# Two graph network layers with attention, scatter-add, gather and normalisation

A Trainium2 kernel in Tile, and a series of changes to it. Each change is traced through the code, then its result is given.

The edges are cut into tiles of 128 and groups of 14 tiles, and each group works on a window of 128 node rows. In the first layer the Vector engine builds one-hot and duplicate-merging matrices, the PE multiplies them with the window's features into PSUM, and the Pool queue scatter-adds the merged rows into two DRAM tables. A middle pass sums the tables four blocks at a time, normalises each head, writes up to five blocks of normalised rows to `x1d` and the projection of every block to `pd`. The second layer gathers `pd` rows by source, adds a window term, applies Relu, aggregates per window and stores to `out`. PE, ACT, DVE and SP keep the order of the code, `Side` queues interleave the small pieces step by step, and tracked dependencies and slot releases supply the waits.

## The inputs

The reference program's inputs, by name, type and shape:

~~~text
x: float32 [12500, 256]
src: int32 [200000]
dst: int32 [200000]
edge_weight: float32 [200000]
L0_gnn_W: float32 [2, 4, 256, 32]
L0_gnn_b: float32 [2, 4, 32]
L0_gnn_att: float32 [1, 4, 64]
L0_gnn_scale: float32 [2, 4, 32]
L0_gnn_offset: float32 [2, 4, 32]
L1_gnn_W_msg: float32 [512, 256]
L1_gnn_b_msg: float32 [256]
L1_gnn_W_upd: float32 [512, 256]
L1_gnn_b_upd: float32 [256]
L1_gnn_gamma: float32 [256]
L1_gnn_beta: float32 [256]
~~~

## The kernel

This version passes the check below. Parts that the changes do not touch are left out, as marked.

~~~python
from collections import defaultdict, deque
from contextlib import ExitStack
import concourse.bass as bass
import concourse.tile as tile
from concourse import mybir
from concourse._compat import with_exitstack
import concourse._compat as _compat
def _warn_once_fixed(msg, *args, **kwargs):
    kwargs.pop("level", None)
_compat.warn_once_per_call_stack = _warn_once_fixed
_compat.log.warn_once_per_call_stack = _warn_once_fixed
FT = mybir.dt.float32
FR = mybir.dt.float32r
BF = mybir.dt.bfloat16
I32 = mybir.dt.int32
AF = mybir.ActivationFunctionType
OP = mybir.AluOpType
AX = mybir.AxisListType
P = 128
D = 256
HD = 128
H = 4
GT = 14
NTAB = 2
SUP = (3, 3, 3, 3, 2)
KS = max(SUP)
LEAD = 10
BB = 4
EPS_H = 1e-9
EPS_N = 1e-5
class Side:
    def __init__(self):
        self.due = defaultdict(deque)
        self.step = None
    def add(self, step, *pieces):
        for f in pieces:
            if f is not None:
                self.due[step].append(f)
    def begin(self, step):
        for k in sorted(k for k in self.due if k < step):
            self.run(k)
        self.step = step
    def pump(self):
        q = self.due.get(self.step)
        if q:
            q.popleft()()
    def run(self, step):
        q = self.due.pop(step, None)
        while q:
            q.popleft()()
    def end(self):
        self.run(self.step)
    def drain(self):
        for k in sorted(self.due):
            self.run(k)
@with_exitstack
def kernel_body(
    ctx: ExitStack,
    tc: tile.TileContext,
    x: bass.AP,
# ... lines 61 to 75 left out
):
    nc = tc.nc
    N = x.shape[0]
    E = src.shape[0]
    NB = -(-N // P)
    NT = -(-E // P)
    GE = GT * P
    NG = -(-E // GE)
    ROWS = NB * P
    ntile = [min(GT, NT - g * GT) for g in range(NG)]
    def nrows(t):
        return min(P, E - t * P)
    eng = mybir.EngineType
    fast = ctx.enter_context(ExitStack())
    fast.enter_context(tc.manual_schedule(engines={eng.PE, eng.Activation, eng.DVE, eng.SP}))
    sync_dep = mybir.DependencyInfo(mybir.DependencyClass.Sync, mybir.DependencyReason.DATA)
    consts = ctx.enter_context(tc.tile_pool(name="consts", bufs=1))
    dram = ctx.enter_context(tc.tile_pool(name="dram", bufs=1, space=bass.MemoryType.DRAM))
    tabs = [dram.tile([ROWS + KS * P, D], FT, name=f"tab{i}") for i in range(NTAB)]
    x1d = dram.tile([ROWS, D], FT, name="x1d")
    pd = dram.tile([ROWS, D], FT, name="pd")
    def bcast_row(ap1d, n):
        return ap1d.rearrange("(o n) -> o n", o=1).to_broadcast([P, n])
    NCH = -(-NT // P)
    srcf = consts.tile([P, NT], FT, name="srcf")
    rel = consts.tile([P, NT], FT, name="rel")
    srci = srcf.bitcast(I32)
    basei = consts.tile([1, NG], I32, name="basei")
    baseB = consts.tile([P, NG], FT, name="baseB")
    baseP = consts.tile([P, NG], FT, name="baseP")
    dcol = consts.tile([P, NG], FT, name="dcol")
    yx = consts.tile([P, NB, D], FT, name="yx")
    atts = consts.tile([P, NB, H], FT, name="atts")
    dpj = consts.tile([P, P], FT, name="dpj")
    ident = consts.tile([P, P], FT, name="ident")
    tri = consts.tile([P, KS * P], FT, name="tri")
    iotac = consts.tile([P, P], FT, name="iotac")
    pcol = consts.tile([P, 1], FT, name="pcol")
    dumpc = consts.tile([P, KS], FT, name="dumpc")
    ones = consts.tile([P, P], FT, name="ones")
    epsh = consts.tile([P, 1], FT, name="epsh")
    epsn = consts.tile([P, 1], FT, name="epsn")
    nc.gpsimd.iota(dpj, pattern=[[-1, P]], base=0, channel_multiplier=1,
                   allow_small_or_imprecise_dtypes=True)
    nc.gpsimd.iota(iotac, pattern=[[1, P]], base=0, channel_multiplier=0,
                   allow_small_or_imprecise_dtypes=True)
    nc.gpsimd.iota(pcol, pattern=[[0, 1]], base=0, channel_multiplier=1,
                   allow_small_or_imprecise_dtypes=True)
    nc.gpsimd.iota(dumpc, pattern=[[P, KS]], base=ROWS, channel_multiplier=1,
                   allow_small_or_imprecise_dtypes=True)
    nc.vector.memset(ones, 1.0)
# ... lines 127 to 131 left out
    w0s = consts.tile([P, 2, 8, 32], FT, name="w0s")
    b0b = consts.tile([P, D], FT, name="b0b")
    atb = consts.tile([P, 2, H, 32], FT, name="atb")
    scb = consts.tile([P, D], FT, name="scb")
    ofb = consts.tile([P, D], FT, name="ofb")
    wmc = consts.tile([P, 2, D], FT, name="wmc")
    wmr = []
    mvs = consts.tile([P, NB, 2], FT, name="mvs")
    rsd = consts.tile([P, NB], FT, name="rsd")
    nmr = consts.tile([P, NB], FT, name="nmr")
    def load_l0_consts():
        w0v = w0.rearrange("o h (c p) k -> p c (o h) k", p=P)
        for c in range(2):
            nc.scalar.dma_start(w0s[:, c], w0v[:, c])
        nc.scalar.dma_start(b0b, bcast_row(b0.rearrange("o h k -> (o h k)"), D))
        for o in range(2):
            nc.scalar.dma_start(atb[:, o], att[0:1, :, o * 32:(o + 1) * 32].to_broadcast([P, H, 32]))
        nc.scalar.dma_start(scb, bcast_row(sc0.rearrange("o h k -> (o h k)"), D))
        nc.scalar.dma_start(ofb, bcast_row(of0.rearrange("o h k -> (o h k)"), D))
    def base_reg(g):
        return nc.sync.value_load(basei[0:1, g:g + 1], min_val=0, max_val=N - P)
    with ExitStack() as l0:
        dcp = l0.enter_context(tc.tile_pool(name="dcp", bufs=1))
        meta = l0.enter_context(tc.tile_pool(name="meta", bufs=2))
        xin = l0.enter_context(tc.tile_pool(name="xin", bufs=3))
        feat = l0.enter_context(tc.tile_pool(name="feat", bufs=2))
        oh = l0.enter_context(tc.tile_pool(name="oh", bufs=2))
        msgp = l0.enter_context(tc.tile_pool(name="msgp", bufs=5))
        ps = l0.enter_context(tc.tile_pool(name="ps0", bufs=2, space=bass.MemoryType.PSUM))
        adjc = dcp.tile([P, NT], FT, name="adjc")
        zero = consts.tile([P, 4, D], FT, name="zero", tag="zw").rearrange("p c n -> p (c n)")
        nc.gpsimd.memset(zero, 0.0)
        brow = dcp.tile([1, NG], I32, name="brow")
        bf = dcp.tile([1, NG], FT, name="bf")
        topc = dcp.tile([1, NG], FT, name="topc")
        nc.gpsimd.iota(topc, pattern=[[P, NG]], base=0, channel_multiplier=0,
                       allow_small_or_imprecise_dtypes=True)
        if NG > 1:
# ... lines 170 to 173 left out
        if NG > 2:
            nc.vector.tensor_scalar(bf[:, 1:NG - 1], brow[:, 1:NG - 1], float(N - P), None, op0=OP.min)
            nc.vector.tensor_tensor(bf[:, 1:NG - 1], bf[:, 1:NG - 1], topc[:, 1:NG - 1], op=OP.min)
        nc.vector.memset(bf[:, NG - 1:NG], float(N - P))
        nc.vector.tensor_copy(basei, bf)
        raw = {}
        def meta_span(c):
            t0 = c * P
            nt = min(P, NT - t0)
            return t0, nt, min(nt, E // P - t0)
        def meta_load(c):
            t0, nt, full = meta_span(c)
            raw[c] = []
            for i, ap in enumerate((src, dst, ew)):
                r = meta.tile([P, P], ap.dtype, name=f"mr{i}")
                if full < nt:
                    nc.vector.memset(r[:nt], 0)
                if full:
                    nc.sync.dma_start(r[:full], ap[t0 * P:(t0 + full) * P].rearrange("(r q) -> r q", q=P))
                if full < nt:
                    nc.sync.dma_start(r[full:nt, :E % P],
                                      ap[(t0 + full) * P:E].rearrange("(o q) -> o q", o=1))
                raw[c].append(r)
        def meta_part(c, i):
            t0, nt, full = meta_span(c)
            f = r = raw[c][i]
            if i < 2:
                f = meta.tile([P, P], FT, name=f"mf{i}", bufs=1)
                nc.vector.tensor_copy(f[:nt], r[:nt])
            pt = ps.tile([P, 512], FT, name="tp")
            nc.tensor.transpose(pt[:, :nt], f[:nt], ident[:nt, :nt])
            nc.scalar.copy((srcf, rel, adjc)[i][:, t0:t0 + nt], pt[:, :nt])
        def rel_group(g):
            sl = slice(g * GT, g * GT + ntile[g])
            nc.vector.tensor_scalar(rel[:, sl], rel[:, sl], baseB[:, g:g + 1], None, op0=OP.subtract)
        xw = {}
        xb = {}
        G = {}
        def load_group(g):
            if g < NG:
                b = base_reg(g) if g else 0
                xw[g] = xin.tile([P, D], FT, name="xw")
                nc.sync.dma_start(xw[g], x[bass.ds(b, P), :])
            if g < NB:
                xb[g] = xin.tile([P, D], FT, name="xb")
                n = min(P, N - g * P)
                if n < P:
                    nc.vector.memset(xb[g], 0.0)
                nc.sync.dma_start(xb[g][:n], x[g * P:g * P + n, :])
        def feat_tasks(g):
            ww, bb = g < NG, g < NB
            o0, o1 = (0 if bb else 1), (2 if ww else 1)
            lo, hi = o0 * HD, o1 * HD
            st = {}
            def flat(t):
                return t.rearrange("p o k -> p (o k)")[:, lo:hi]
            def heads(t):
                return t[:, o0:o1].rearrange("p o (h k) -> p (o h) k", h=H)
            def transposes():
                tp = ps.tile([P, 512], FT, name="tp")
# ... lines 234 to 239 left out
                xT = feat.tile([P, 4, P], FT, name="xT")
                a, z = (0 if ww else 2), (4 if bb else 2)
                nc.scalar.copy(xT[:, a:z].rearrange("p c q -> p (c q)"), tp[:, a * P:z * P])
                st["xT"] = xT
            def offsets():
                nc.vector.tensor_tensor(yx[:, g, :], xb[g], ofb, op=OP.add)
            def project():
                fp = ps.tile([P, D], FT, name="fp", bufs=1)
                for o in range(o0, o1):
                    for c in range(2):
                        nc.tensor.matmul(
                            fp[:, o * HD:(o + 1) * HD], st["xT"][:, (2 + c) if o == 0 else c, :],
                            w0s[:, c, o * 4:(o + 1) * 4, :].rearrange("p a k -> p (a k)"),
                            start=(c == 0), stop=(c == 1))
                st["fp"] = fp
            def bias():
                R = feat.tile([P, 2, HD], FT, name="R")
                nc.vector.tensor_tensor(flat(R), st["fp"][:, lo:hi], b0b[:, lo:hi], op=OP.add)
                nc.scalar.activation(flat(R), flat(R), AF.Relu)
                st["R"] = R
            def att_mult():
                tm = feat.tile([P, 2, HD], FT, name="tm", bufs=1)
                nc.vector.tensor_tensor(flat(tm), flat(st["R"]),
                                        atb.rearrange("p o h k -> p (o h k)")[:, lo:hi], op=OP.mult)
                st["tm"] = tm
            def att_sum():
                st["a"] = feat.tile([P, 2 * H], FT, name="a")
                nc.vector.tensor_reduce(st["a"][:, o0 * H:o1 * H], heads(st["tm"]), AX.X, OP.add)
            def mean_sum():
                st["m"] = feat.tile([P, 2 * H], FT, name="m")
                nc.vector.tensor_reduce(st["m"][:, o0 * H:o1 * H], heads(st["R"]), AX.X, OP.add)
            def mean():
                m = st["m"][:, o0 * H:o1 * H]
                nc.vector.tensor_single_scalar(m, m, 1.0 / 32, op=OP.mult)
            def leaky_n():
                st["an"] = feat.tile([P, H], FT, name="an")
                a = st["a"][:, H:2 * H]
                nc.vector.scalar_tensor_tensor(st["an"], a, 0.2, a, op0=OP.mult, op1=OP.max)
            def leaky_s():
                a = st["a"][:, 0:H]
                nc.vector.scalar_tensor_tensor(atts[:, g, :], a, 0.2, a, op0=OP.mult, op1=OP.max)
            def centre():
                F = feat.tile([P, 3, HD], FT, name="F", bufs=3)
# ... lines 283 to 286 left out
                if bb:
                    st["q"] = feat.tile([P, HD], FT, name="q", bufs=1)
                    nc.scalar.activation(st["q"], F[:, 0], AF.Square)
            def attend():
                F = st["F"]
                nc.vector.tensor_tensor(F[:, 2].rearrange("p (h k) -> p h k", h=H),
                                        F[:, 1].rearrange("p (h k) -> p h k", h=H),
                                        st["an"][:, :, None].to_broadcast([P, H, 32]), op=OP.mult)
            def var():
                v = st["v"] = feat.tile([P, H], FT, name="v")
                nc.vector.tensor_reduce(v, st["q"].rearrange("p (h k) -> p h k", h=H), AX.X, OP.add)
                nc.scalar.activation(v, v, AF.Sqrt, bias=epsh, scale=1.0 / 32)
            def rstd():
                nc.vector.reciprocal(st["v"], st["v"])
            def norm():
                c = st["F"][:, 0].rearrange("p (h k) -> p h k", h=H)
                nc.vector.tensor_tensor(c, c, st["v"][:, :, None].to_broadcast([P, H, 32]), op=OP.mult)
            def scale():
                c = st["F"][:, 0]
                nc.vector.tensor_tensor(c, c, scb[:, 0:HD], op=OP.mult)
            def put():
                nc.vector.tensor_tensor(yx[:, g, 0:HD], yx[:, g, 0:HD], st["F"][:, 0], op=OP.add)
            def add(work, s):
                w = lambda f: f if ww else None
                k = lambda f: f if bb else None
                work.add(s - 9, transposes)
                work.add(s - 7, project)
                work.add(s - 5, bias, k(offsets))
                work.add(s - 4, att_mult, mean_sum, w(lambda: rel_group(g)))
                work.add(s - 3, att_sum, mean, centre)
                work.add(s - 2, w(leaky_n), k(leaky_s), w(attend), k(var))
                work.add(s - 1, k(rstd), k(norm), k(scale), k(put))
            return add
        def zero_table(i, engine, step):
            n = ROWS + KS * P
            tv = tabs[i].rearrange("(p r) w -> p (r w)", p=P)
            w = (n // P) * D
            return [lambda k=k, z=min(step, w - k): engine.dma_start(tv[:, k:k + z], zero[:, :z])
                    for k in range(0, w, step)]
        load_group(0)
        meta_load(0)
        load_l0_consts()
        for f in zero_table(0, nc.scalar, 4 * D):
            f()
        for i in range(3):
            meta_part(0, i)
        bp = ps.tile([P, D], FT, name="fp", bufs=1)
# ... lines 334 to 342 left out
        for g in range(NG):
            j = k = 0
            first[g] = len(steps)
            while j < ntile[g]:
                n = min(SUP[k], ntile[g] - j)
                steps.append((g, j, n))
                j, k = j + n, k + 1
        last = len(steps)
        def load_proj():
            wmr.append(consts.tile([P, 4, D], FT, name="wms", tag="zw"))
            nc.sync.dma_start(wmr[0], wm.rearrange("(c p) n -> p c n", p=P))
        def centre_proj():
            cs = ps.tile([P, 512], FT, name="tp")[:, :D]
            for c in range(2):
                nc.tensor.matmul(cs, ones, wmr[0][:, c, :], start=(c == 0), stop=(c == 1))
            for c in range(2):
                nc.vector.scalar_tensor_tensor(wmc[:, c, :], cs, -1.0 / D, wmr[0][:, c, :],
                                               op0=OP.mult, op1=OP.add)
        off = [P * i * (i + 1) // 2 for i in range(KS + 1)]
        st = {}
        rps = {}
        inflight = [[] for _ in range(NTAB)]
        def widths(s):
            g, j, n = steps[s]
            return [nrows(g * GT + j + i) for i in range(n)]
        def stage_row(s):
            g, j, n = steps[s]
            e0 = (g * GT + j) * P
            w = min(n * P, E - e0)
            rp = oh.tile([P, KS * P], I32, name="rp", bufs=3)
            nc.sync.dma_start(rp[:, :w], bcast_row(src[e0:e0 + w], w))
            rps[s] = rp
        def stage_sl(s):
            g, j, n = steps[s]
            t0 = g * GT + j
            w = widths(s)
            rp = rps.pop(s)
            o = oh.tile([P, KS, P], FT, name="o")
            sl = oh.tile([P, off[KS]], FT, name="sl")
            cn = oh.tile([P, KS], FT, name="cn")
            ix = oh.tile([P, KS], I32, name="ix", bufs=4)
            for i in reversed(range(n)):
                t, r, c = t0 + i, w[i], i * P + w[i]
                m0 = (KS - 1 - i) * P
                nc.vector.tensor_scalar(o[:r, i], iotac[:r], rel[:r, t:t + 1], adjc[:r, t:t + 1],
                                        op0=OP.is_equal, op1=OP.mult)
                work.pump()
                nc.vector.scalar_tensor_tensor(sl[:r, off[i]:off[i] + c], rp[:r, :c], srcf[:r, t:t + 1],
                                               tri[:r, m0:m0 + c], op0=OP.is_equal, op1=OP.mult,
                                               accum_out=cn[:r, i:i + 1])
                work.pump()
            parts = [(P, 0, n)] if w[-1] == P else [(P, 0, n - 1), (w[-1], n - 1, n)]
            for r, a, z in parts:
                if z > a:
                    nc.vector.scalar_tensor_tensor(cn[:r, a:z], cn[:r, a:z], 1.5, dumpc[:r, a:z],
                                                   op0=OP.is_gt, op1=OP.mult)
                    work.pump()
                    nc.vector.tensor_tensor(ix[:r, a:z], cn[:r, a:z], srcf[:r, t0 + a:t0 + z], op=OP.max)
            st[s] = (o, sl, ix)
        def stage_m(s):
# ... lines 403 to 405 left out
            mp = ps.tile([P, KS * P], FT, name="mp")
# ... lines 407 to 410 left out
            M = oh.tile([P, KS * P], FT, name="M")
            c = (n - 1) * P + w[-1]
            nc.scalar.copy(M[:, :c], mp[:, :c])
            st[s] = (M, ix)
        def stage_b(s):
            g, j, n = steps[s]
            w = widths(s)
            M, ix = st.pop(s)
            Gw = G[g][:, 1:3].rearrange("p o k -> p (o k)")
            tab = 0 if s < LEAD else s % NTAB
            before, now = inflight[tab], []
            for i0 in range(0, n, 2):
                m = min(2, n - i0)
                op = ps.tile([P, 2, D], FT, name="op")
                for i in range(m):
                    r = w[i0 + i]
                    nc.tensor.matmul(op[:r, i], M[:, (i0 + i) * P:(i0 + i) * P + r], Gw, start=True, stop=True)
                ms = msgp.tile([P, 2, D], FT, name="ms")
                if w[i0 + m - 1] == P:
                    nc.scalar.copy(ms[:, :m], op[:, :m])
                else:
                    for i in range(m):
                        nc.scalar.copy(ms[:w[i0 + i], i], op[:w[i0 + i], i])
                for i in range(m):
                    r = w[i0 + i]
                    ins = nc.gpsimd.indirect_dma_start(
                        out=tabs[tab][:, :],
                        out_offset=bass.IndirectOffsetOnAxis(ap=ix[:r, i0 + i:i0 + i + 1], axis=0),
                        in_=ms[:r, i], in_offset=None, compute_op=OP.add).ins
                    for p in now:
                        tc.declare_no_dep(ins, p, reason="the rows of a run are distinct")
                    for p in before:
                        tc.add_manual_dep(ins, p.name, sync_dep, reason="the run before it on this table")
                    now.append(ins)
            inflight[tab] = now
        for s in range(min(2, last)):
            stage_row(s)
        zeros = zero_table(1, nc.sync, 2 * D)
        for k, f in enumerate(zeros):
            work.add(k * LEAD // len(zeros), f)
        work.add(LEAD, load_proj)
        work.add(LEAD + 6, centre_proj)
        for c in range(1, NCH):
            s = max(0, c * P // 3 - 60) + 2 * c
            work.add(s, lambda c=c: meta_load(c))
            for i in range(3):
                work.add(s + 4 + i, lambda c=c, i=i: meta_part(c, i))
        for g in range(max(NG, NB)):
            s = first[g] if g < NG else last + 8 + 5 * (g - NG)
            if g:
                work.add(s - 14, lambda g=g: load_group(g))
            feat_tasks(g)(work, s)
        for s in range(last + 1):
            if s + 2 < last:
# ... lines 465 to 470 left out
                stage_b(s - 1)
            work.end()
        work.drain()
    late = ctx.enter_context(tc.tile_pool(name="late", bufs=1))
    wus = late.tile([P, 4, D], FT, name="wus")
    bmb = late.tile([P, D], FT, name="bmb")
    bub = late.tile([P, D], FT, name="bub")
    gab = late.tile([P, D], FT, name="gab")
    beb = late.tile([P, D], FT, name="beb")
    wms = wmr[0]
    xin = ctx.enter_context(tc.tile_pool(name="xin1", bufs=6))
    wk = ctx.enter_context(tc.tile_pool(name="wk", bufs=2))
    def load_l1_consts():
        nc.scalar.dma_start(wus, wu.rearrange("(c p) n -> p c n", p=P))
        for t, a in ((bmb, bm), (bub, bu), (gab, ga), (beb, be)):
            nc.scalar.dma_start(t, bcast_row(a, D))
    def store_x1(b):
        t = wk.tile([P, D], FT, name="x1b", bufs=3)
        nc.scalar.activation(t, yx[:, b, :], AF.Identity, bias=nmr[:, b:b + 1], scale=rsd[:, b:b + 1])
        nc.sync.dma_start(x1d[b * P:(b + 1) * P, :], t)
    xw = {}
    Q = {}
    agg = {}
    aggs = {}
    breg = {}
    def load_group(g):
        breg[g] = base_reg(g)
        xw[g] = xin.tile([P, D], FT, name="xw")
        nc.sync.dma_start(xw[g], x1d[bass.ds(breg[g], P), :])
    def prep(g, ps, b1):
        st = {}
        c = [slice(0, P), slice(P, D)]
        def transposes():
            tp = ps.tile([P, D], FT, name="tp", bufs=b1)
            for i in range(2):
                nc.tensor.transpose(tp[:, c[i]], xw[g][:, c[i]], ident)
            xT = wk.tile([P, D], FT, name="xT", bufs=3)
            nc.scalar.copy(xT, tp)
            Q[g] = {"xT": xT}
        def mm0():
            st["qp"] = ps.tile([P, D], FT, name="qm", bufs=b1 + (b1 > 1))
            nc.tensor.matmul(st["qp"], Q[g]["xT"][:, c[0]], wms[:, 2, :], start=True, stop=False)
        def mm1():
            nc.tensor.matmul(st["qp"], Q[g]["xT"][:, c[1]], wms[:, 3, :], start=False, stop=True)
        def bias():
            st["qf"] = wk.tile([P, D], FT, name="qf", bufs=1)
            nc.vector.tensor_tensor(st["qf"], st["qp"], bmb, op=OP.add)
        def high():
            st["qh"] = wk.tile([P, D], FR, name="qh")
            nc.vector.tensor_copy(st["qh"], st["qf"])
        def low():
            ql = wk.tile([P, D], FR, name="ql")
            nc.vector.tensor_tensor(ql, st["qf"], st["qh"].bitcast(FT), op=OP.subtract)
            Q[g]["hl"] = (st["qh"], ql)
        def add(work, s):
            work.add(s, transposes)
            work.add(s + 1, mm0)
            work.add(s + 2, mm1)
            work.add(s + 3, bias)
            work.add(s + 4, high, low)
        return add
    with ExitStack() as bar:
        sp = bar.enter_context(tc.tile_pool(name="sp", bufs=4))
        bw = bar.enter_context(tc.tile_pool(name="bw", bufs=2))
        ps = bar.enter_context(tc.tile_pool(name="ps1", bufs=3, space=bass.MemoryType.PSUM))
        nbat = -(-NB // BB)
        S = {}
        nc.vector.tensor_copy(srci, srcf)
        def table_part(q, i):
            b, n = span(q)
            if i == 0:
                S[q] = sp.tile([P, BB, D], FT, name="S")
            v = tabs[i][b * P:(b + n) * P, :].rearrange("(b p) w -> p b w", p=P)
            if i == 0:
                ins = nc.sync.dma_start(S[q][:, :n], v).ins
            else:
                ins = nc.gpsimd.dma_start(S[q][:, :n], v, accum_op=OP.add).ins
            for p in inflight[i]:
                tc.add_manual_dep(ins, p.name, sync_dep, reason="all sums are in the table")
        bs = {}
        def span(q):
            b = q * BB
            return b, min(BB, NB - b)
        def heads_a(q):
            b, n = span(q)
            A = bw.tile([P, BB, HD], FT, name="A", bufs=3)
            Q = bw.tile([P, BB, HD], FT, name="Q")
            nc.vector.tensor_tensor(A[:, :n].rearrange("p b (h k) -> p b h k", h=H),
                                    S[q][:, :n, 0:HD].rearrange("p b (h k) -> p b h k", h=H),
                                    atts[:, b:b + n, :, None].to_broadcast([P, n, H, 32]), op=OP.mult)
            nc.vector.tensor_tensor(A[:, :n], A[:, :n], S[q][:, :n, HD:D], op=OP.add)
            nc.scalar.activation(Q[:, :n], A[:, :n], AF.Square)
            bs[q] = {"A": A, "Q": Q}
        def heads_b(q):
            b, n = span(q)
            v = bw.tile([P, BB * H], FT, name="v")
            nc.vector.tensor_reduce(v[:, :n * H], bs[q]["Q"][:, :n].rearrange("p b (h k) -> p (b h) k", h=H),
                                    AX.X, OP.add)
            nc.scalar.activation(v[:, :n * H], v[:, :n * H], AF.Sqrt, bias=epsh, scale=1.0 / 32)
            bs[q]["v"] = v
        def heads_c(q):
            b, n = span(q)
            A, v = bs[q]["A"], bs[q]["v"]
            A3 = A[:, :n].rearrange("p b (h k) -> p (b h) k", h=H)
            nc.vector.reciprocal(v[:, :n * H], v[:, :n * H])
            nc.vector.tensor_tensor(A3, A3, v[:, :n * H, None].to_broadcast([P, n * H, 32]), op=OP.mult)
            nc.gpsimd.tensor_tensor(A[:, :n], A[:, :n], scb[:, None, HD:D].to_broadcast([P, n, HD]), op=OP.mult)
            nc.gpsimd.tensor_tensor(yx[:, b:b + n, HD:D], yx[:, b:b + n, HD:D], A[:, :n], op=OP.add)
        def stats(q):
            b, n = span(q)
            bst = bw.tile([P, BB, 6], FT, name="bst")
            for i in range(n):
# ... lines 583 to 586 left out
        def rstd(q):
            b, n = span(q)
            nc.vector.reciprocal(rsd[:, b:b + n], rsd[:, b:b + n])
            nc.vector.scalar_tensor_tensor(nmr[:, b:b + n], mvs[:, b:b + n, 0], -1.0, rsd[:, b:b + n],
                                           op0=OP.mult, op1=OP.mult)
        xTs, pts, pps = {}, {}, {}
        def proj_t(b):
            tp = ps.tile([P, D], FT, name="tp")
            for c in range(2):
                nc.tensor.transpose(tp[:, c * P:(c + 1) * P], yx[:, b, c * P:(c + 1) * P], ident)
            xTs[b] = bw.tile([P, 2, P], FT, name="xT", bufs=4)
            nc.scalar.copy(xTs[b].rearrange("p c q -> p (c q)"), tp)
        def proj_m(b):
            pp = ps.tile([P, D], FT, name="qm", bufs=4)
            for c in range(2):
                nc.tensor.matmul(pp, xTs[b][:, c, :], wmc[:, c, :], start=(c == 0), stop=(c == 1))
            pps[b] = pp
        def proj_s(b):
            q, i = b // BB, b % BB
            if i == 0:
                pts[q] = bw.tile([P, BB, D], FT, name="pt")
            nc.scalar.activation(pts[q][:, i], pps.pop(b), AF.Copy, scale=rsd[:, b:b + 1])
            if i == BB - 1 or b == NB - 1:
                n = i + 1
                nc.scalar.dma_start(pd[q * BB * P:(q * BB + n) * P, :].rearrange("(b p) w -> p b w", p=P),
                                  pts[q][:, :n])
        def proj(i):
            if 0 <= i < NB:
                proj_t(i)
            if 0 <= i - 2 < NB:
                proj_m(i - 2)
            if 0 <= i - 4 < NB:
                proj_s(i - 4)
        for q in range(min(3, nbat)):
            table_part(q, 0)
        for q in range(min(3, nbat)):
            table_part(q, 1)
        load_l1_consts()
        early = Side()
        for b in range(min(5, NB)):
            early.add(8 + b // 2, lambda b=b: store_x1(b))
        for g in range(min(2, NG)):
            early.add(13 + g, lambda g=g: load_group(g))
            prep(g, ps, 3)(early, 15 + 5 * g)
        if NG > 2:
            early.add(16, lambda: load_group(2))
        ok = lambda q: 0 <= q < nbat
        for q in range(nbat + 5):
            early.begin(q)
            if ok(q + 3):
                table_part(q + 3, 0)
            if ok(q):
                heads_a(q)
            if ok(q + 2) and q + 2 >= 3:
                table_part(q + 2, 1)
            if ok(q - 1):
                heads_b(q - 1)
            pieces = list(range((q - 4) * BB, (q - 3) * BB)) if q < nbat + 4 else list(range(nbat * BB, NB + 4))
            for i in pieces[:2]:
                proj(i)
            if ok(q - 3):
                stats(q - 3)
            if ok(q - 1):
                heads_c(q - 1)
            if ok(q - 3):
                rstd(q - 3)
            for i in pieces[2:]:
                proj(i)
            early.end()
        early.drain()
    with ExitStack() as l1:
        gat = l1.enter_context(tc.tile_pool(name="gat", bufs=7))
        oh = l1.enter_context(tc.tile_pool(name="oh1", bufs=3))
        ps = l1.enter_context(tc.tile_pool(name="ps2", bufs=2, space=bass.MemoryType.PSUM))
        def finish(g):
            st = {}
            c = [slice(0, P), slice(P, D)]
            def total():
                aggs[g] = wk.tile([P, D], FT, name="ag")
                nc.scalar.copy(aggs[g], agg.pop(g))
            def shift():
                if g + 1 < NG:
                    se = wk.tile([P, P], FT, name="se")
                    nc.vector.tensor_scalar(se, dpj, dcol[:, g:g + 1], None, op0=OP.is_equal)
                    Q[g]["se"] = se
            def transposes():
                tp = ps.tile([P, D], FT, name="tp", bufs=1)
                for i in range(2):
                    nc.tensor.transpose(tp[:, c[i]], aggs[g][:, c[i]], ident)
                st["aT"] = wk.tile([P, D], FT, name="aT")
                nc.scalar.copy(st["aT"], tp)
            def upd(i):
                def f():
                    if i == 0:
                        st["up"] = ps.tile([P, D], FT, name="up", bufs=1)
                    a = Q[g]["xT"] if i < 2 else st["aT"]
                    nc.tensor.matmul(st["up"], a[:, c[i % 2]], wus[:, i, :], start=(i == 0), stop=(i == 3))
                return f
            def bias():
                st["h"] = wk.tile([P, D], FT, name="h")
                nc.vector.tensor_tensor(st["h"], st["up"], bub, op=OP.add)
                nc.scalar.activation(st["h"], st["h"], AF.Relu)
            def stats():
                st["bst"] = wk.tile([P, 6], FT, name="bst")
                nc.vector.bn_stats(st["bst"], st["h"])
            def aggr():
                st["mv"] = wk.tile([P, 2], FT, name="mv")
                st["rs"] = wk.tile([P, 1], FT, name="rs")
                nc.vector.bn_aggr(st["mv"], st["bst"])
                nc.scalar.activation(st["rs"], st["mv"][:, 1:2], AF.Sqrt, bias=epsn, scale=1.0)
            def recip():
                nc.vector.reciprocal(st["rs"], st["rs"])
            def apply(name):
                def f():
                    nm = wk.tile([P, 1], FT, name="nm")
                    nc.vector.scalar_tensor_tensor(nm, st["mv"][:, 0:1], -1.0, st["rs"], op0=OP.mult, op1=OP.mult)
                    y = st["h"] if name == "h" else wk.tile([P, D], FT, name=name)
                    nc.scalar.activation(y, st["h"], AF.Identity, bias=nm, scale=st["rs"])
                    st[name] = y
                return f
            def elem(b, op):
                return lambda: nc.vector.tensor_tensor(st["h"], st["h"], b, op=op)
            def store():
                nc.sync.dma_start(out[bass.ds(breg[g], P), :], st["o"])
            def add(work, s):
                work.add(s, total, shift)
                work.add(s + 1, transposes)
                for i in range(4):
                    work.add(s + 3 + i, upd(i))
                work.add(s + 7, bias)
                work.add(s + 8, stats, aggr)
                work.add(s + 9, recip, apply("h"), elem(gab, OP.mult))
                work.add(s + 10, elem(beb, OP.add))
                work.add(s + 11, elem(xw[g], OP.add))
                work.add(s + 12, stats, aggr)
                work.add(s + 13, recip, apply("o"))
                work.add(s + 14, store)
            return add
        steps = []
        first = {}
        npair = GT // 2
        for g in range(NG):
            first[g] = len(steps)
            for j in range(0, ntile[g], 2):
                steps.append((g, j, min(2, ntile[g] - j), j // 2))
        last = len(steps)
        gb = {}
        st = {}
        def gather(s):
            g, j, n, k = steps[s]
            gb[s] = gat.tile([P, 2, D], FT, name="gb")
            for i in range(n):
                t = g * GT + j + i
                r = nrows(t)
                nc.gpsimd.indirect_dma_start(
                    out=gb[s][:r, i], out_offset=None, in_=pd[:, :],
                    in_offset=bass.IndirectOffsetOnAxis(ap=srci[:r, t:t + 1], axis=0))
        def full(s):
            g, j, n, k = steps[s]
            return n == 2 and nrows(g * GT + j + 1) == P
        work = Side()
        drow = {}
        def stage_row(s):
            g, j, n, k = steps[s]
            e0 = (g * GT + j) * P
            w = min(n * P, E - e0)
            drow[s] = oh.tile([P, 2 * P], I32, name="dr", bufs=4)
            nc.sync.dma_start(drow[s][:, :w], bcast_row(dst[e0:e0 + w], w))
        def stage_a(s):
            g, j, n, k = steps[s]
            t0 = g * GT + j
            nr = sum(nrows(t0 + i) for i in range(n))
            oT = oh.tile([P, 2 * P], FR, name="oT")
            o = oh.tile([P, 2, P], FT, name="o")
# ... lines 761 to 763 left out
            if full(s):
                if s % 2:
                    nc.vector.tensor_tensor(o, iotac[:, None, :].to_broadcast([P, 2, P]),
                                            rel[:, t0:t0 + 2, None].to_broadcast([P, 2, P]), op=OP.is_equal)
                else:
                    for i in range(n):
# ... lines 770 to 775 left out
            qp = ps.tile([P, 2, D], FT, name="qp")
# ... lines 777 to 782 left out
        def stage_b(s):
            g, j, n, k = steps[s]
            o, qp = st[s]
            z = gb[s]
            if full(s):
                nc.vector.tensor_tensor(z, qp, z, op=OP.add)
                work.pump()
                nc.scalar.activation(z, z, AF.Relu)
            else:
                for i in range(n):
                    r = nrows(g * GT + j + i)
                    nc.vector.tensor_tensor(z[:r, i], qp[:r, i], z[:r, i], op=OP.add)
                    nc.scalar.activation(z[:r, i], z[:r, i], AF.Relu)
            work.pump()
        def stage_c(s):
# ... lines 798 to 800 left out
            if j == 0:
                agg[g] = ps.tile([P, D], FT, name="agg")
# ... lines 803 to 817 left out
        GA = 4
# ... lines 819 to 836 left out
    flag = consts.tile([1, 1], I32, name="flag")
    with ExitStack() as fl:
        fp = fl.enter_context(tc.tile_pool(name="fl", bufs=1))
        ps = fl.enter_context(tc.tile_pool(name="psf", bufs=1, space=bass.MemoryType.PSUM))
        bad = fp.tile([P, 4], FT, name="bad")
        ext = fp.tile([P, 8], FT, name="ext")
# ... lines 843 to 857 left out
        pf = ps.tile([1, 1], FT, name="pf")
# ... lines 859 to 867 left out
def slow_path(tc, x, src, dst, ew, out, c):
    nc = tc.nc
    N, E = x.shape[0], src.shape[0]
    rn = max(r for r in range(1, P + 1) if N % r == 0)
    re = max(r for r in range(1, P + 1) if E % r == 0)
    with ExitStack() as ctx:
        dram = ctx.enter_context(tc.tile_pool(name="sdram", bufs=1, space=bass.MemoryType.DRAM))
        sb = ctx.enter_context(tc.tile_pool(name="ssb", bufs=1))
        ps = ctx.enter_context(tc.tile_pool(name="sps", bufs=1, space=bass.MemoryType.PSUM))
        table = lambda name, w, extra=0: dram.tile([N + extra, w], FT, name=name)
        gt, st, yt, at = table("s_g", D), table("s_sum", D, P), table("s_y", D), table("s_att", H)
        x1t, pt, qt, aggt = table("s_x1", D), table("s_p", D), table("s_q", D), table("s_agg", D, P)
        zero = sb.tile([P, D], FT, name="szero")
        dump = sb.tile([P, 1], FT, name="sdump")
# ... lines 882 to 885 left out
        def tile_(r, w, name, dt=FT):
            return sb.tile([r, w], dt, name=name)
        def heads(t):
            return t.rearrange("p (h k) -> p h k", k=32)
        def per_head(v, r, n):
            return v[:, :, None].to_broadcast([r, n, 32])
        def transposed(t, r, name):
            tT = sb.tile([P, 2, r], FT, name=name)
            for i in range(2):
                tp = ps.tile([P, r], FT, name="stp")
                nc.tensor.transpose(tp, t[:, i * P:(i + 1) * P], c["ident"][:r, :r])
                nc.scalar.copy(tT[:, i, :], tp)
            return tT
        def product(parts, r, name):
            acc = ps.tile([r, D], FT, name="smm")
            for i, (tT, w) in enumerate(parts):
                nc.tensor.matmul(acc, tT, w, start=(i == 0), stop=(i == len(parts) - 1))
            return acc
        def rsqrt(v, r, eps, scale):
            nc.scalar.activation(v, v, AF.Sqrt, bias=eps[:r], scale=scale)
            nc.vector.reciprocal(v, v)
        def centred(t, r, n, name):
            m = tile_(r, n, name + "m")
            o = tile_(r, n * 32, name)
            nc.vector.tensor_reduce(m, heads(t), AX.X, OP.add)
            nc.vector.tensor_single_scalar(m, m, 1.0 / 32, op=OP.mult)
            nc.vector.tensor_tensor(heads(o), heads(t), per_head(m, r, n), op=OP.subtract)
            return o
# ... lines 914 to 921 left out
        def norm(t, r, name):
            bst, mv, o = tile_(r, 6, name + "s"), tile_(r, 2, name + "a"), tile_(r, D, name)
            nc.vector.bn_stats(bst, t)
            nc.vector.bn_aggr(mv, bst)
            rsqrt(mv[:, 1:2], r, c["epsn"], 1.0)
            nc.vector.tensor_scalar(o, t, mv[:, 0:1], mv[:, 1:2], op0=OP.subtract, op1=OP.mult)
            return o
        def column(ap, i, r, name, dt):
            t = tile_(r, 1, name, dt)
            nc.sync.dma_start(t, ap.rearrange("(e o) -> e o", o=1)[bass.ds(i, r), :])
            return t
        def gathered(tab, idx, r, name):
            t = tile_(r, D, name)
            nc.gpsimd.indirect_dma_start(out=t, out_offset=None, in_=tab[:, :],
                                         in_offset=bass.IndirectOffsetOnAxis(ap=idx[:, :1], axis=0))
            return t
        def add_rows(tab, ap, i, idx, vals, r):
            row = sb.tile([r, r], I32, name="srow")
# ... lines 940 to 945 left out
            acc = ps.tile([r, D], FT, name="sacc")
# ... lines 947 to 1024 left out
_INS = ["x", "src", "dst", "edge_weight", "L0_gnn_W", "L0_gnn_b", "L0_gnn_att", "L0_gnn_scale",
        "L0_gnn_offset", "L1_gnn_W_msg", "L1_gnn_b_msg", "L1_gnn_W_upd", "L1_gnn_b_upd",
        "L1_gnn_gamma", "L1_gnn_beta"]
def kernel(**inputs):
# ... lines 1029 to 1035 left out
    for name in _INS:
        a = _np.ascontiguousarray(inputs[name])
        arrays[f"in_{name}_dram"] = a
        args.append(nc.dram_tensor(f"in_{name}_dram", a.shape, _mybir.dt.from_np(a.dtype), kind="ExternalInput").ap())
    shape = inputs["x"].shape
    args.append(nc.dram_tensor("out_0_dram", shape, _mybir.dt.float32, kind="ExternalOutput").ap())
# ... lines 1042 to 1046 left out
~~~

## The check

Each version is built for the chip and then run in the instruction-level simulator with its race detector on. The run must end, and the outputs must be finite and agree with the reference within bounds. A version can fail by a data race (a PSUM bank conflict among them), a semaphore race, a deadlock, NaN or inf, wrong values, a read of memory that it has not written, or a refusal by the build. The simulator fills memory that was never written with NaN and refuses most reads of bytes that still belong to an earlier tile. Tile gives a tile its slot at its first write; tiles of one tag take their slots in the order in which the code first writes them, while other ready work may be reordered; a deadlock over slots is found when the kernel is built.

## Change 1, to the kernel above

~~~diff
--- before.py
+++ after.py
@@ -24,7 +24,7 @@
 NTAB = 2
 SUP = (3, 3, 3, 3, 2)
 KS = max(SUP)
-LEAD = 10
+LEAD = 8
 BB = 4
 EPS_H = 1e-9
 EPS_N = 1e-5
@@ -211,7 +211,7 @@
         G = {}
         def load_group(g):
             if g < NG:
-                b = base_reg(g) if g else 0
+                b = base_reg(g)
                 xw[g] = xin.tile([P, D], FT, name="xw")
                 nc.sync.dma_start(xw[g], x[bass.ds(b, P), :])
             if g < NB:
@@ -317,16 +317,15 @@
                 work.add(s - 2, w(leaky_n), k(leaky_s), w(attend), k(var))
                 work.add(s - 1, k(rstd), k(norm), k(scale), k(put))
             return add
-        def zero_table(i, engine, step):
+        def zero_table(i, engine):
             n = ROWS + KS * P
             tv = tabs[i].rearrange("(p r) w -> p (r w)", p=P)
             w = (n // P) * D
-            return [lambda k=k, z=min(step, w - k): engine.dma_start(tv[:, k:k + z], zero[:, :z])
-                    for k in range(0, w, step)]
-        load_group(0)
+            return [lambda k=k, z=min(4 * D, w - k): engine.dma_start(tv[:, k:k + z], zero[:, :z])
+                    for k in range(0, w, 4 * D)]
         meta_load(0)
         load_l0_consts()
-        for f in zero_table(0, nc.scalar, 4 * D):
+        for f in zero_table(0, nc.scalar):
             f()
         for i in range(3):
             meta_part(0, i)
@@ -445,7 +444,7 @@
             inflight[tab] = now
         for s in range(min(2, last)):
             stage_row(s)
-        zeros = zero_table(1, nc.sync, 2 * D)
+        zeros = zero_table(1, nc.sync)
         for k, f in enumerate(zeros):
             work.add(k * LEAD // len(zeros), f)
         work.add(LEAD, load_proj)
@@ -457,8 +456,7 @@
                 work.add(s + 4 + i, lambda c=c, i=i: meta_part(c, i))
         for g in range(max(NG, NB)):
             s = first[g] if g < NG else last + 8 + 5 * (g - NG)
-            if g:
-                work.add(s - 14, lambda g=g: load_group(g))
+            work.add(s - 14, lambda g=g: load_group(g))
             feat_tasks(g)(work, s)
         for s in range(last + 1):
             if s + 2 < last:
@@ -530,23 +528,24 @@
             work.add(s + 4, high, low)
         return add
     with ExitStack() as bar:
-        sp = bar.enter_context(tc.tile_pool(name="sp", bufs=4))
+        sp = bar.enter_context(tc.tile_pool(name="sp", bufs=3))
         bw = bar.enter_context(tc.tile_pool(name="bw", bufs=2))
         ps = bar.enter_context(tc.tile_pool(name="ps1", bufs=3, space=bass.MemoryType.PSUM))
         nbat = -(-NB // BB)
         S = {}
         nc.vector.tensor_copy(srci, srcf)
-        def table_part(q, i):
-            b, n = span(q)
-            if i == 0:
-                S[q] = sp.tile([P, BB, D], FT, name="S")
-            v = tabs[i][b * P:(b + n) * P, :].rearrange("(b p) w -> p b w", p=P)
-            if i == 0:
-                ins = nc.sync.dma_start(S[q][:, :n], v).ins
-            else:
-                ins = nc.gpsimd.dma_start(S[q][:, :n], v, accum_op=OP.add).ins
-            for p in inflight[i]:
-                tc.add_manual_dep(ins, p.name, sync_dep, reason="all sums are in the table")
+        def bload(q):
+            b = q * BB
+            n = min(BB, NB - b)
+            S[q] = sp.tile([P, BB, D], FT, name="S")
+            for i in range(NTAB):
+                v = tabs[i][b * P:(b + n) * P, :].rearrange("(b p) w -> p b w", p=P)
+                if i == 0:
+                    ins = nc.sync.dma_start(S[q][:, :n], v).ins
+                else:
+                    ins = nc.gpsimd.dma_start(S[q][:, :n], v, accum_op=OP.add).ins
+                for p in inflight[i]:
+                    tc.add_manual_dep(ins, p.name, sync_dep, reason="all sums are in the table")
         bs = {}
         def span(q):
             b = q * BB
@@ -608,7 +607,7 @@
             nc.scalar.activation(pts[q][:, i], pps.pop(b), AF.Copy, scale=rsd[:, b:b + 1])
             if i == BB - 1 or b == NB - 1:
                 n = i + 1
-                nc.scalar.dma_start(pd[q * BB * P:(q * BB + n) * P, :].rearrange("(b p) w -> p b w", p=P),
+                nc.sync.dma_start(pd[q * BB * P:(q * BB + n) * P, :].rearrange("(b p) w -> p b w", p=P),
                                   pts[q][:, :n])
         def proj(i):
             if 0 <= i < NB:
@@ -618,9 +617,7 @@
             if 0 <= i - 4 < NB:
                 proj_s(i - 4)
         for q in range(min(3, nbat)):
-            table_part(q, 0)
-        for q in range(min(3, nbat)):
-            table_part(q, 1)
+            bload(q)
         load_l1_consts()
         early = Side()
         for b in range(min(5, NB)):
@@ -633,12 +630,8 @@
         ok = lambda q: 0 <= q < nbat
         for q in range(nbat + 5):
             early.begin(q)
-            if ok(q + 3):
-                table_part(q + 3, 0)
             if ok(q):
                 heads_a(q)
-            if ok(q + 2) and q + 2 >= 3:
-                table_part(q + 2, 1)
             if ok(q - 1):
                 heads_b(q - 1)
             pieces = list(range((q - 4) * BB, (q - 3) * BB)) if q < nbat + 4 else list(range(nbat * BB, NB + 4))
@@ -652,6 +645,8 @@
                 rstd(q - 3)
             for i in pieces[2:]:
                 proj(i)
+            if ok(q + 3):
+                bload(q + 3)
             early.end()
         early.drain()
     with ExitStack() as l1:
~~~

The change sets LEAD to 8, queues group 0's load with a register base, widens the second table's zero fills, merges table_part into bload over three S slots, and moves the pd stores to the SP queue. Two things are to be checked: whether every fill from zero precedes load_proj and the first scatter into tabs[1], and whether heads_a(q) frees S[q] without needing SP work behind bload(q + 3).

In zero_table `w` is (NB + 3) * D, so table 1 gets ceil((NB + 3) / 4) fills of at most 4 * D columns, the width of `zero`. Fill k is queued at `k * LEAD // len(zeros)`, never above 7. `Side` runs steps in ascending order, and load_proj, whose tile shares the one slot of tag "zw" with `zero`, is at step 8. Every fill is traced first. `s % NTAB` first gives table 1 at s = 9, and the tracked overlap on tabs[1] orders that scatter behind the fills.

Apart from the accumulating transfer of its own bload, only heads_a reads S[q], in two Vector instructions traced before bload(q + 3). Their A slot was last used by heads_c(q - 3), two iterations back. The latest pd store ahead of that load concerns batch q - 5, whose rstd ran in iteration q - 2. No wait points forward on SP.

load_group(0) runs at step -14, its transposes at -9. The same rel columns index row 0 onward in the starting kernel's first layer and base_reg(0) onward in its second, so base_reg(0) is 0.

Verdict: it passes the check.

Result: the version passed the check.

## Change 2, on top of change 1

~~~diff
--- before.py
+++ after.py
@@ -202,7 +202,7 @@
                 nc.vector.tensor_copy(f[:nt], r[:nt])
             pt = ps.tile([P, 512], FT, name="tp")
             nc.tensor.transpose(pt[:, :nt], f[:nt], ident[:nt, :nt])
-            nc.scalar.copy((srcf, rel, adjc)[i][:, t0:t0 + nt], pt[:, :nt])
+            nc.vector.tensor_copy((srcf, rel, adjc)[i][:, t0:t0 + nt], pt[:, :nt])
         def rel_group(g):
             sl = slice(g * GT, g * GT + ntile[g])
             nc.vector.tensor_scalar(rel[:, sl], rel[:, sl], baseB[:, g:g + 1], None, op0=OP.subtract)
~~~

The change moves the copy of each metadata transpose from PSUM into srcf, rel or adjc from the Scalar engine to the Vector engine. Two things are to be checked: whether each transpose into pt can finish without any Vector instruction placed behind the copy that waits for it, and whether the columns of srcf, rel and adjc are written before rel_group and stage_sl read them.

For i < 2 the transpose reads `f`, written by `nc.vector.tensor_copy(f[:nt], r[:nt])`, which stands ahead of the moved copy on Vector. For i = 2 it reads the raw tile of meta_load. The tag "tp" has two slots. The other printed users, transposes and centre_proj, read their tile within the call that writes it, as meta_part does. The transpose therefore waits only for work traced ahead of the copy, and nothing behind the copy on Vector is needed.

Chunk 0 is copied by direct calls, and rel_group(0) comes at step -4. Chunk 1 has s = 2, so its copies are at steps 6 to 8, while tile 128 lies in group 9, with rel_group at 41 and its steps from 45. Each further chunk delays the copies by at most 45 steps and its first group by at least 9 * 5 = 45, so the lead never shrinks. The Trainium skill's page "VectorE: DVE Perf Modes" says that the drain between Vector instructions does not make a Vector read after a Vector write safe and that a semaphore does; the tracked dependency supplies it. The fp32 values read from PSUM are unchanged.

Verdict: it passes the check.

Result: the version passed the check.

## Change 3, to the kernel above

~~~diff
--- before.py
+++ after.py
@@ -457,8 +457,7 @@
                 work.add(s + 4 + i, lambda c=c, i=i: meta_part(c, i))
         for g in range(max(NG, NB)):
             s = first[g] if g < NG else last + 8 + 5 * (g - NG)
-            if g:
-                work.add(s - 14, lambda g=g: load_group(g))
+            work.add(s - 14, lambda g=g: load_group(g))
             feat_tasks(g)(work, s)
         for s in range(last + 1):
             if s + 2 < last:
~~~

The change queues load_group(0) at step -14 as well, so that group 0's xw and xb are loaded a second time after the direct call. Two things are to be checked: whether the first xw and xb tiles, which nothing reads, give back their slots in the three-buffer xin pool before later groups need them, and whether transposes and offsets of group 0 read the tiles of the second load.

The direct call writes tile 0 of tags xw and xb, the call queued at 0 - 14 = -14 writes tile 1, and group g >= 1 writes tile g + 1. Each tag has three slots. Group 2, tile 3, needs the slot of tile 0, whose only accessor is its own load; that tile is released when the transfer completes, and the transfer is ahead on SP. Group g >= 3 needs the slot of tile g - 2, which is group g - 3, the same distance as in the kernel it starts from. The second load itself takes a free slot, and the three stage_row loads ahead of it each take one of the three rp buffers. No slot wait closes a circle.

`Side` runs step -14 before transposes at -9 and offsets at -5. The second call rebinds `xw[g]` and `xb[g]`, and offsets looks up `xb[g]` only when it is called, so its dependency is recorded on the new tile. `b = base_reg(g) if g else 0` gives 0 both times and x is an input, so both transfers carry rows 0 to 127 and the values are the same.

Verdict: it passes the check.

Result: the version passed the check.
